# A change to a kernel

A Trainium2 kernel in raw Bass. Each change is traced through the code before it is run; then its result is given, and at the end why.

## The inputs

From the reference program:

~~~python
kernel_name = 'mk_sandwich_d2_jaxref_r8_48b1c0'
~~~

The reference program's inputs, by name, type and shape:

~~~text
L0_attn_x: float32 [2, 1024, 128]
L0_attn_mem: float32 [64, 128]
L0_attn_wq: float32 [128, 128]
L0_attn_wk: float32 [128, 128]
L0_attn_wv: float32 [128, 128]
L0_attn_wo: float32 [128, 128]
L0_attn_w1: float32 [512, 128]
L0_attn_b1: float32 [512]
L0_attn_w2: float32 [128, 512]
L0_attn_b2: float32 [128]
L0_attn_lin1: float32 [128, 128]
L0_attn_lin2: float32 [128, 128]
L0_attn_alpha: float32 []
L0_attn_theta: float32 []
L0_ffn_router_w: float32 [8, 128]
L0_ffn_Wg: float32 [8, 352, 128]
L0_ffn_Wu: float32 [8, 352, 128]
L0_ffn_Wd: float32 [8, 128, 352]
L1_attn_Wd_q_w: float32 [128, 64]
L1_attn_Wd_q_b: float32 [64]
L1_attn_Wu_q_w: float32 [64, 128]
L1_attn_Wu_q_b: float32 [128]
L1_attn_Wq_r_w: float32 [64, 128]
L1_attn_Wq_r_b: float32 [128]
L1_attn_Wk_r_w: float32 [128, 128]
L1_attn_Wk_r_b: float32 [128]
L1_attn_Wd_kv_w: float32 [128, 64]
L1_attn_Wd_kv_b: float32 [64]
L1_attn_Wu_k_w: float32 [64, 128]
L1_attn_Wu_k_b: float32 [128]
L1_attn_Wu_v_w: float32 [64, 128]
L1_attn_Wu_v_b: float32 [128]
L1_attn_Wo_w: float32 [128, 128]
L1_attn_Wo_b: float32 [128]
L1_ffn_W_r: float32 [128, 128]
L1_ffn_W_k: float32 [128, 128]
L1_ffn_W_v: float32 [128, 128]
L1_ffn_mu_r: float32 [128]
L1_ffn_mu_k: float32 [128]
~~~

## The kernel

This version passes the check below. Parts that the changes do not touch are left out, as marked.

~~~python
from contextlib import ExitStack
import numpy as np
import concourse.bass as bass
from concourse import mybir
F32 = mybir.dt.float32
BF16 = mybir.dt.bfloat16
U32 = mybir.dt.uint32
ALU = mybir.AluOpType
ACT = mybir.ActivationFunctionType
AX = mybir.AxisListType
P = 128
B, S, D = 2, 1024, 128
# ... lines 13 to 16 left out
TOK = B * S
# ... lines 18 to 21 left out
KW = P + WIN
PADC = P * (T0 + 1)
E, TOPK, I = 8, 2, 352
NH1, DH1 = 16, 8
DC = 64
NB = 512
# ... lines 28 to 38 left out
    at, out = 0, {}
# ... lines 40 to 45 left out
        self.sem, self.n = sem, 0
    def add(self, ins):
        self.n += 1
        ins.then_inc(self.sem, 1)
        return self.n
def build(nc, packA, packB, packC, x_in, mem, out):
# ... lines 52 to 55 left out
    with ctx:
        def sb(name, shape, dt=F32, c=ctx):
            return c.enter_context(nc.sbuf_tensor(name, shape, dt))
        def sem(name):
            return ctx.enter_context(nc.semaphore(name))
# ... lines 61 to 63 left out
        def w(name):
            for off, t in held:
                if name in off:
                    a, n = off[name]
                    return t[:, a:a + n]
# ... lines 69 to 74 left out
        ps = ctx.enter_context(nc.psum_tensor("ps", [P, 8, NB], F32))
# ... lines 76 to 84 left out
        XNT = sb("XNT", [P, TOK])
# ... lines 86 to 117 left out
def residual_norm(nc, sems, ident, ps, X, Y, mv, XNT, epsc, number, out=None):
    NJ = TT // 4
    with ExitStack() as c:
        def sb(name, shape, dt=F32):
            return c.enter_context(nc.sbuf_tensor("r%d_" % number + name, shape, dt))
# ... lines 123 to 205 left out
                        ins.then_inc(sems["turned"], 1)
# ... lines 207 to 214 left out
def first_layer(nc, sem, w, ident, idb, ps, X, Y, y_stat, epsc, WA, WB, packA, packB, x_in, mem,
                loaded_a, loaded_b, loaded_x):
    SCALE = 1.0 / float(np.sqrt(DH0).astype(np.float32))
    with ExitStack() as c0:
        def sb(name, shape, dt=F32):
            return c0.enter_context(nc.sbuf_tensor(name, shape, dt))
# ... lines 221 to 225 left out
        with ExitStack() as c:
            def sbi(name, shape, dt=F32):
                return c.enter_context(nc.sbuf_tensor(name, shape, dt))
# ... lines 229 to 241 left out
            mem_in, dve_done, var_ready, std_ready = (sem("mem_in"), sem("l0_dve_done"), sem("l0_var_ready"),
                                                      sem("l0_std_ready"))
            x_padded = sem("x_padded")
            xn_ready, turned, xt_ready = sem("l0_xn_ready"), sem("l0_turned"), sem("l0_xt_ready")
            qk_ready, q_out, k_out, v_ready, v_out = (sem("qk_ready"), sem("q_out"), sem("k_out"), sem("v_ready"),
# ... lines 247 to 250 left out
            with nc.Block() as block:
# ... lines 252 to 277 left out
                def _(dve):
                    chain = Count(dve_done)
# ... lines 280 to 298 left out
                    dve.wait_ge(dve_done, chain.add(dve.tensor_copy(b1h[:, 0, :], b1)))
                    chain.add(dve.tensor_copy(b1s[0:1, :], b1h[0:1, 0, :]))
                    dve.wait_ge(dve_done, chain.add(dve.tensor_tensor(b1t[:, 0, :], b1, b1h[:, 0, :], ALU.subtract)))
                    dve.wait_ge(dve_done, chain.add(dve.tensor_copy(b1h[:, 1, :], b1t[:, 0, :])))
                    chain.add(dve.tensor_copy(b1s[32:33, :], b1h[32:33, 1, :]))
                    dve.wait_ge(dve_done, chain.add(dve.tensor_tensor(b1t[:, 1, :], b1t[:, 0, :], b1h[:, 1, :], ALU.subtract)))
                    dve.wait_ge(dve_done, chain.add(dve.tensor_copy(b1s[64:65, :], b1t[64:65, 1, :])))
                    dve.wait_ge(dve_done, chain.add(dve.tensor_scalar(nwoT[:, :], w("woT"), -1.0, None, ALU.mult)))
                @block.scalar
                def _(act):
# ... lines 309 to 311 left out
                    act.activation(std[:, :, :], mv[:, :, 1:2], ACT.Sqrt, bias=epsc[:, :]).then_inc(std_ready, 1)
                    for j in range(5):
                        act.wait_ge(turned, j + 1)
                        n = NB if j < 4 else P
                        act.activation(XT[:, NPM + NB * j:NPM + NB * j + n], ps[:, j % 2, 0:n], ACT.Copy).then_inc(xt_ready, 1)
                    act.wait_ge(loaded_a, 16)
                    for j in range(5):
                        n = NB if j < 4 else PADC - 4 * NB
                        act.wait_ge(qk_ready, 2 * j + 1)
                        act.activation(QT[:, NB * j:NB * j + n], ps[:, 2 + j % 2, 0:n], ACT.Copy).then_inc(q_out, 1)
                        act.wait_ge(qk_ready, 2 * j + 2)
# ... lines 323 to 327 left out
                    for j in range(5):
                        act.wait_ge(v_ready, j + 1)
                        m = min(4, T0 + 1 - 4 * j)
                        act.activation(V[:, 4 * j:4 * j + m, :],
                                       ps[:, 6 + j % 2, 0:m * P].rearrange("p (t d) -> p t d", d=P),
                                       ACT.Copy).then_inc(v_out, 1)
                    act.wait_ge(v_out, 5)
                @block.tensor
                def _(pe):
                    pe.wait_ge(loaded_a, 16)
                    pe.wait_ge(mem_in, 32)
                    for t in range(T0):
# ... lines 340 to 343 left out
                        if t % 4 == 3 or t == T0 - 1:
                            ins.then_inc(turned, 1)
                    pe.wait_ge(x_padded, 2)
                    for j in range(5):
# ... lines 348 to 352 left out
                        pe.matmul(ps[:, 2 + j % 2, 0:n], w("wqT"), XT[:, NB * j:NB * j + n], start=True, stop=True).then_inc(qk_ready, 1)
                        pe.matmul(ps[:, 4 + j % 2, 0:n], w("wkT"), XT[:, NB * j:NB * j + n], start=True, stop=True).then_inc(qk_ready, 1)
# ... lines 355 to 375 left out
            SB = (0, 1)
            OB, ZB, HB, EB = 2, 3, 4, 5
            with nc.Block() as block:
                @block.tensor
                def _(pe):
                    pe.wait_ge(cast, 4)
                    for s in range(T0 + 2):
                        t, g, l = s, s - 1, s - 2
                        if t < T0:
# ... lines 385 to 388 left out
                            for k in range(2):
                                dst = ps[:, SB[k], 0:2 * KW]
# ... lines 391 to 393 left out
                            ins.then_inc(q["s_ready"], 1)
# ... lines 395 to 448 left out
                def _(act):
                    for s in range(T0 + 1):
# ... lines 451 to 456 left out
                        if t < T0:
# ... lines 458 to 461 left out
                            for h in range(NH0):
                                act.activation(Pm[:, h, :], ps[:, SB[h // 2], KW * (h % 2):KW * (h % 2 + 1)], ACT.Exp,
                                               bias=nbias[:, h:h + 1], scale=SCALE,
# ... lines 465 to 471 left out
                        if t < T0:
# ... lines 473 to 475 left out
                            act.activation(PTB[:, :, :], ps[0:WIN, SB[1], :].rearrange("p (k n) -> p k n", k=NH0),
                                           ACT.Copy).then_inc(q["ptb_out"], 1)
                        if 0 <= g < T0:
# ... lines 479 to 481 left out
                            act.activation(errT[:, :], ps[:, EB, P:2 * P], ACT.Copy).then_inc(q["errt_ready"], 1)
                        if t < T0:
# ... lines 484 to 486 left out
                            act.activation(Osb[:, :], ps[:, OB, 0:P], ACT.Copy).then_inc(q["osb_ready"], 1)
                @block.vector
                def _(dve):
                    dve.wait_ge(x_in_ready, 16)
                    for s in range(T0 + 1):
                        t, g = s, s - 1
                        if t < T0:
                            dve.wait_ge(q["s_ready"], t + 1)
# ... lines 495 to 501 left out
                            dve.tensor_scalar(nbias[:, :], nmax[:, t % 2, :], SCALE, None, ALU.mult).then_inc(q["nbias_ready"], 1)
                        if 0 <= g < T0:
# ... lines 504 to 507 left out
                            dve.scalar_tensor_tensor(out=H2[:, :], in0=Th[:, :], scalar=1.0, in1=ps[:, ZB, :],
                                                     op0=ALU.add, op1=ALU.mult).then_inc(q["h_ready"], 1)
                            dve.wait_ge(q["h_ready"], g + 1)
                            dve.scalar_tensor_tensor(out=U[:, :], in0=Th[:, :], scalar=1.0, in1=H2[:, :],
                                                     op0=ALU.subtract, op1=ALU.mult).then_inc(q["u_done"], 1)
# ... lines 513 to 521 left out
                        if 0 <= g < T0:
# ... lines 523 to 530 left out
                            dve.scalar_tensor_tensor(out=W2[:, :], in0=Th[:, :], scalar=2.0, in1=U[:, :],
                                                     op0=ALU.mult, op1=ALU.subtract).then_inc(q["w_done"], 1)
                        if t < T0:
                            dve.wait_ge(q["osb_ready"], t + 1)
                            dve.tensor_tensor(OT[:, P * t:P * (t + 1)], Osb[:, :], ps[:, OB, P:2 * P], ALU.mult).then_inc(q["ot_ready"], 1)
                        if 0 <= g < T0:
# ... lines 537 to 541 left out
                            dve.scalar_tensor_tensor(out=dz[:, :], in0=W2[:, :], scalar=2.0, in1=ps[:, ZB, :],
                                                     op0=ALU.add, op1=ALU.mult).then_inc(q["dz_ready"], 1)
# ... lines 544 to 553 left out
def updated_mlp(nc, sem, w, ident, ps, XT, OT, dzsum, errsum, G1, G2, Y, y_stat, loaded_b):
    with ExitStack() as c:
        def sb(name, shape, dt=F32):
            return c.enter_context(nc.sbuf_tensor("um_" + name, shape, dt))
# ... lines 558 to 566 left out
        dve_done, bsum_ready, g2t_ready, g2s_ready, new_ready = (sem("um_dve_done"), sem("um_bsum_ready"),
# ... lines 568 to 570 left out
        g_psum, tanh_ready, mg_ready, turned, y_ready = (sem("um_g_psum"), sem("um_tanh_ready"), sem("um_mg_ready"),
                                                         sem("um_turned"), sem("um_y_ready"))
        a_done = sem("um_a_done")
        NJ = TOK // NB
        cols = [SM * (j // 2) + NPM + NB * (j % 2) for j in range(NJ)]
        with nc.Block() as block:
            @block.vector
            def _(dve):
                chain = Count(dve_done)
# ... lines 580 to 583 left out
                dve.wait_ge(dve_done, chain.n)
# ... lines 585 to 588 left out
                dve.wait_ge(dve_done, chain.n)
                dve.scalar_tensor_tensor(out=w1n[:, :], in0=G1, scalar=nth[:, 2:3], in1=w1k[:, :],
                                         op0=ALU.mult, op1=ALU.add).then_inc(new_ready, 1)
                dve.wait_ge(bsum_ready, 1)
                dve.scalar_tensor_tensor(out=b1n[:, :], in0=ps[:, 0, 0:HC], scalar=nth[:, 2:3], in1=b1k[:, :],
                                         op0=ALU.mult, op1=ALU.add).then_inc(new_ready, 1)
                dve.scalar_tensor_tensor(out=b2n[:, :], in0=ps[:, 0, HC:HC + 1], scalar=nth[:, 0:1], in1=b2k[:, :],
                                         op0=ALU.mult, op1=ALU.add).then_inc(new_ready, 1)
                dve.wait_ge(g2t_ready, 1)
                dve.scalar_tensor_tensor(out=w2n[:, :], in0=ps[:, 1, :], scalar=nth[:, 1:2], in1=w2k[:, :],
                                         op0=ALU.mult, op1=ALU.add).then_inc(new_ready, 1)
                for j in range(NJ):
# ... lines 601 to 607 left out
                    dve.scalar_tensor_tensor(out=a1[:, :], in0=t1[:, :], scalar=1.0, in1=swaT[:, :],
                                             op0=ALU.add, op1=ALU.mult).then_inc(a_done, 1)
                    dve.wait_ge(tanh_ready, 2 * j + 2)
                    dve.wait_ge(mem_ready, j + 1)
                    dve.scalar_tensor_tensor(out=a2[:, :], in0=t2[:, :], scalar=1.0, in1=memT[:, :],
                                             op0=ALU.add, op1=ALU.mult).then_inc(a_done, 1)
                    dve.wait_ge(a_done, 2 * j + 2)
                    if j:
                        dve.wait_ge(turned, j)
# ... lines 617 to 624 left out
            def _(pe):
# ... lines 626 to 643 left out
                for j in range(NJ):
# ... lines 645 to 662 left out
                    ins.then_inc(turned, 1)
# ... lines 664 to 666 left out
            def _(act):
                act.wait_ge(new_ready, 4)
                for j in range(NJ):
                    for k in range(HC):
# ... lines 671 to 673 left out
                        act.activation(hT[:, k, :], ps[:, k, :], ACT.Silu, bias=b1n[:, k:k + 1]).then_inc(h_ready, 1)
# ... lines 675 to 678 left out
                    act.activation(memT[:, :], ps[:, 4, :], ACT.Identity, bias=b2n[:, :]).then_inc(mem_ready, 1)
# ... lines 680 to 683 left out
                    act.wait_ge(turned, j + 1)
# ... lines 685 to 687 left out
def wait(eng, sem, value):
    if isinstance(value, int) and value <= 0:
        return
    eng.wait_ge(sem, value)
def experts(nc, sem, w, ident, ps, XNT, Y, y_stat, loaded_b, WC, packC, loaded_c):
    with ExitStack() as c:
        def sb(name, shape, dt=F32):
            return c.enter_context(nc.sbuf_tensor("ex_" + name, shape, dt))
# ... lines 696 to 699 left out
        dve_done, logits_ready, d_ready, e_ready = sem("ex_dve_done"), sem("ex_logits_ready"), sem("ex_d_ready"), sem("ex_e_ready")
        with nc.Block() as block:
            @block.sync
            def _(sp):
                sp.dma_start(WC[:, :], packC).then_inc(loaded_c, 16)
            @block.tensor
            def _(pe):
                pe.wait_ge(loaded_b, 16)
                for t in range(TT):
                    ins = pe.matmul(ps[:, 0, E * t:E * (t + 1)], XNT[:, P * t:P * (t + 1)], w("routerT"), start=True, stop=True)
# ... lines 710 to 715 left out
            def _(dve):
                chain = Count(dve_done)
                def then(ins):
                    dve.wait_ge(dve_done, chain.add(ins))
                dve.wait_ge(logits_ready, 1)
                then(dve.tensor_copy(L[:, :, :], ps[:, 0, 0:TT * E].rearrange("p (t e) -> p t e", e=E)))
                for t in range(TT):
                    n = chain.add(dve.max(M8[:, t, :], L[:, t, :]))
                dve.wait_ge(dve_done, n)
                for t in range(TT):
                    n = chain.add(dve.max_index(I8[:, t, :], M8[:, t, :], L[:, t, :]))
                then(dve.tensor_tensor(dd[:, :, :], M8[:, :, 1:2], M8[:, :, 0:1], ALU.subtract))
                dve.nop().then_inc(d_ready, 1)
                dve.wait_ge(e_ready, 1)
                then(dve.tensor_scalar(dn[:, :, :], ee[:, :, :], 1.0, None, ALU.add))
                then(dve.reciprocal(w1[:, :, :], dn[:, :, :]))
                then(dve.tensor_tensor(w2[:, :, :], ee[:, :, :], w1[:, :, :], ALU.mult))
                then(dve.tensor_copy(IF[:, :, :], I8[:, :, 0:2]))
                no = w("expert_no").unsqueeze(1).to_broadcast([P, TT, E])
                for k, (cc, CC, ww) in enumerate(((c1, C1, w1), (c2, C2, w2))):
                    then(dve.tensor_tensor(cc[:, :, :], IF[:, :, k:k + 1].to_broadcast([P, TT, E]), no, ALU.is_equal))
                    then(dve.tensor_tensor(CC[:, :, :], cc[:, :, :], ww[:, :, :].to_broadcast([P, TT, E]), ALU.mult))
                then(dve.tensor_tensor(COMB[:, :, :], C1[:, :, :], C2[:, :, :], ALU.add))
        NJ, NC = TOK // NB, E * I // P
# ... lines 740 to 744 left out
        ct_psum, ct_out, comb_out, cb_ready, gu_ready, silu_ready, cw_ready, mixed, h_ready, down_done, yt_out, turned, y_out = (
            sem("ex_" + n) for n in ("ct_psum ct_out comb_out cb_ready gu_ready silu_ready cw_ready mixed h_ready down_done yt_out "
                                     "turned y_out").split())
# ... lines 748 to 762 left out
        with nc.Block() as block:
            @block.tensor
            def _(pe):
                pe.transpose(ps[:, TB, 0:P], COMB[:, :, :].rearrange("p t e -> p (t e)"), ident).then_inc(ct_psum, 1)
                def gate_up(i, ch):
                    n = NC * i + ch
                    x = XNT[:, bass.ds(NB * i, NB)]
# ... lines 770 to 773 left out
                def down(i, ch):
                    wait(pe, h_ready, NC * i + ch + 1)
                    if ch == 0:
                        wait(pe, yt_out, i)
                    pe.matmul(ps[:, YB, :], wd[:, D * ch:D * (ch + 1)], h[:, ch % 2, :], start=(ch == 0),
                              stop=(ch == NC - 1)).then_inc(down_done, 1)
                def turn(i):
# ... lines 781 to 786 left out
                    ins.then_inc(turned, 1)
                def body(i, first):
                    for ch in range(NC):
                        gate_up(i, ch)
                        if ch >= 2:
                            down(i, ch - 2)
                        elif not first:
                            down(i - 1, NC + ch - 2)
# ... lines 795 to 800 left out
                for ch in (NC - 2, NC - 1):
                    down(NJ - 1, ch)
                turn(NJ - 1)
            @block.scalar
            def _(act):
                act.wait_ge(ct_psum, 1)
                act.activation(combT[:, :], ps[:, TB, 0:P], ACT.Copy).then_inc(ct_out, 1)
                def sum_out(i):
                    wait(act, down_done, NC * (i + 1))
                    wait(act, turned, i)
                    act.activation(yT[:, :], ps[:, YB, :], ACT.Copy).then_inc(yt_out, 1)
                def y_of(i):
                    wait(act, turned, i + 1)
                    act.activation(Y[:, bass.ds(4 * i, 4), :], ps[:, TB, :].rearrange("p (t d) -> p t d", d=D),
                                   ACT.Copy).then_inc(y_out, 1)
# ... lines 816 to 831 left out
            def _(pool):
                def body(i):
                    for ch in range(NC):
# ... lines 835 to 839 left out
                        pool.tensor_tensor(cw[:, ch % 2, :], sg[:, ch % 2, :], CB[:, e, :], ALU.mult).then_inc(cw_ready, 1)
# ... lines 841 to 844 left out
            def _(dve):
                def body(i, first, last):
                    for ch in range(NC):
                        n = NC * i + ch
                        _, rest = owners(ch)
                        wait(dve, cw_ready, n + 1)
                        if rest:
                            e, a, b = rest
                            wait(dve, silu_ready, n + 1)
                            wait(dve, cb_ready, 16 * (E * i + e + 1))
                            dve.tensor_tensor(cw[a:b, ch % 2, :], sg[a:b, ch % 2, :], CB[a:b, e, :], ALU.mult).then_inc(mixed, 1)
# ... lines 856 to 858 left out
                        dve.tensor_tensor(h[:, ch % 2, :], cw[:, ch % 2, :], ps[:, UB + ch % 4, :], ALU.mult).then_inc(h_ready, 1)
# ... lines 860 to 864 left out
                                    y_stat.results(dve, j)
                body(0, True, False)
                with dve.Fori(1, NJ - 1) as i:
                    body(i, False, False)
                body(NJ - 1, False, True)
                dve.wait_ge(y_out, NJ)
                y_stat.block(dve, Y, NJ - 1)
                y_stat.wait_all(dve)
            @block.sync
            def _(sp):
                sp.wait_ge(ct_out, 1)
                for j in range(NJ):
                    sp.dma_start(comb[j, :, :, :].rearrange("e t p -> t e p"), combT[4 * E * j:4 * E * (j + 1), :]).then_inc(comb_out, 16)
                sp.wait_ge(comb_out, 16 * NJ)
                def body(i):
                    for e in range(E):
                        wait(sp, cb_ready, 16 * (E * i + e))
                        wait(sp, h_ready, NC * (i - 1) + last_chunk(e) + 1)
                        src = comb[bass.ds(i, 1), e, :, :].rearrange("o t p -> (o t p)")
                        sp.dma_start(CB[:, e, :], src.partition_broadcast(P)).then_inc(cb_ready, 16)
                for i in range(NJ):
                    body(i)
                sp.wait_ge(cb_ready, 16 * E * NJ)
def second_attention(nc, sem, w, ident, idb, ps, XNT, Y, y_stat, loaded_c):
    NG = B * NH1 // 4
    KC = S // P
    SCALE = 1.0 / float(np.sqrt(np.float32(NH1 + DC + DC)))
    NR, MR = 9 * DH1, 96
    KR = MR + 3
    NQ = 3
    with ExitStack() as c0:
        def sb(name, shape, dt=F32):
            return c0.enter_context(nc.sbuf_tensor("sa_" + name, shape, dt))
        VA = sb("VA", [P, NG, KC, 4, DH1 + 1])
        ATT = sb("ATT", [P, B, KC, 4, 4 * DH1])
# ... lines 900 to 909 stand in the diff
                sp.wait_ge(st_ready, 2 * (IT * (g - NQ + 1) + 3))
            for i in range(3):
                for j in range(3):
                    r = DH1 * (3 * i + j)
                    for dst, parts, k in ((QS, parts_q, i), (KS, parts_k, j)):
                        src = parts[g, k, :, :] if isinstance(g, int) else parts[bass.ds(g, 1), k, :, :].rearrange("o f n -> (o f) n")
                        sp.dma_start(dst[r:r + DH1, bass.ds(g % NQ, 1), :, :].rearrange("d o h n -> d (o h) n"),
                                     src.rearrange("(h d) n -> d h n", d=DH1)).then_inc(stacked, 16)
# ... lines 918 to 993 stand in the diff
                            ins = dve.tensor_tensor(VA[:, 4 * b:4 * b + 4, kc + n, :, 0:DH1],
                                                    ps[:, 7, P * n:P * (n + 1)].rearrange("p (g h d) -> p g h d", h=4, d=DH1),
                                                    w("b_uv_row").rearrange("p (g h d) -> p g h d", h=4, d=DH1), ALU.add)
# ... lines 997 to 1002 stand in the diff
                    for j in range(NJ):
                        b, pos = j // 2, slice(NB * (j % 2), NB * (j % 2 + 1))
                        for k, parts in enumerate((parts_q, parts_k)):
# ... lines 1006 to 1027 stand in the diff
        def items(last):
            out = []
            for s in range(SLOTS):
                out.append(("scores", s // 4, s % 4))
                if s == 1:
                    out.append(("maxima", 0, 3))
                if s in (10, 18, 26) and not last:
                    out.append(("maxima", 1, s // 8 - 1))
            return out
        def item_count(g, k, half=1):
            return 2 * (IT * g + 3 + k) + half + 1
        def slot_count(g, s, half=1, last=False):
            return item_count(g, items(last).index(("scores", s // 4, s % 4)), half)
        def maxima_item(g, h):
            if h == 3:
                return item_count(g, 2)
            if isinstance(g, int) and g == 0:
                return 2 * (h + 1)
            return item_count(g - 1, items(False).index(("maxima", 1, h)))
        def sums_in_slot(s):
            if s == 0:
                return [(1, KC - 2, 3)]
            if s in (1, 2):
                return [(1, KC - 1, 2 * s - 2), (1, KC - 1, 2 * s - 1)]
            if s in (6, 7, 8):
                return [(0, 0, s - 6)]
            if s == 9:
                return [(0, 0, 3), (0, 1, 0)]
            return [(0, (s - 5) // 4, (s - 5) % 4)] if s > 9 else []
# ... lines 1057 to 1082 stand in the diff
                        wait(pe, stacked, 16 * NSTACK * (g + 1))
                    wait(pe, smax_done, SLOTS * g + x - 1)
                    for n in range(2):
                        ins = pe.matmul(ps[:, 2 * (x % 2) + n, :], QS[0:MR, bass.ds(par, 1), h, P * qt:P * (qt + 1)].rearrange("p o n -> p (o n)"),
                                        KS[0:MR, bass.ds(par, 1), h, NB * n:NB * (n + 1)].rearrange("p o n -> p (o n)"),
                                        start=True, stop=True)
                    ins.then_inc(s_ready, 1)
                def maxima_rows(g, h, at):
                    wait(pe, ms_ready, 4 * g + h + 1)
                    for n in range(2):
                        wait(pe, st_used, at + n - 2)
                        for qt in range(4 * n, 4 * n + 4):
                            ins = pe.matmul(ps[0:KR, ST + n, P * (qt % 4):P * (qt % 4 + 1)], MS[:, h % 2, qt, :], idb[:, :],
                                            start=True, stop=True)
                        ins.then_inc(st_ready, 1)
                def key_scores(g, kc, h, at):
                    par = g % NQ
                    if kc == 0:
                        wait(pe, st_used, maxima_item(g, h))
                    for n in range(2):
                        wait(pe, st_used, at + n - 2)
                        pe.matmul(ps[:, ST + n, :], KS[0:KR, bass.ds(par, 1), h, P * kc:P * (kc + 1)].rearrange("p o n -> p (o n)"),
                                  QS[0:KR, bass.ds(par, 1), h, NB * n:NB * (n + 1)].rearrange("p o n -> p (o n)"),
                                  start=True, stop=True).then_inc(st_ready, 1)
                def values(g, kc, q, last=False):
                    if q == 0:
                        wait(pe, st_used, slot_count(g, 4 * kc + 3, 1, last))
                    if kc == 0:
                        wait(pe, vg_ready, g + 1)
                        wait(pe, rd_ready, 4 * (g - 1) + (4 if q > 1 else 2))
                    for h in range(4):
                        ins = pe.matmul(ps[32 * h:32 * (h + 1), PV + q // 2, NQR * (q % 2):NQR * (q % 2 + 1)], VG[:, kc, h, :],
                                        PR[:, kc % 2, h, NQR * q:NQR * (q + 1)], start=(kc == 0 and q % 2 == 0),
                                        stop=(kc == KC - 1), tile_position=(0, 32 * h), skip_group_check=True)
                    ins.then_inc(pv_done, 1)
                def turn(g, n):
                    wait(pe, ou_ready, 2 * g + n + 1)
                    for qt in range(4):
                        ins = pe.transpose(ps[:, PV + n, P * qt:P * (qt + 1)], OU[:, NB * n + P * qt:NB * n + P * (qt + 1)], ident)
                    ins.then_inc(turned, 1)
                def body(g, first, last):
                    s = 0
                    for k, (kind, kc, h) in enumerate(items(last)):
# ... lines 1126 to 1138 left out
                for h in range(4):
                    for qt in range(KC):
                        row_scores(0, KC * h + qt)
# ... lines 1142 to 1147 left out
                values(NG - 1, KC - 2, 3, True)
                for q in range(4):
                    values(NG - 1, KC - 1, q, True)
                for n in range(2):
                    turn(NG - 1, n)
            @block.scalar
            def _(act):
                def rows_out(g, h, at):
                    for n in range(2):
                        act.wait_ge(st_ready, at + n)
                        act.activation(QS[MR:KR, bass.ds(g % NQ, 1), h, NB * n:NB * (n + 1)], ps[MR:KR, ST + n, :].unsqueeze(1),
                                       ACT.Copy).then_inc(st_used, 1)
                def sums_out(g, n):
                    wait(act, pv_done, SLOTS * g + 4 * (KC - 1) + 2 * (n + 1))
                    act.activation(OU[:, NB * n:NB * (n + 1)], ps[:, PV + n, :], ACT.Copy).then_inc(ou_ready, 1)
                def body(g, first, last):
                    s = 0
                    for k, (kind, kc, h) in enumerate(items(last)):
                        at = item_count(g, k, 0)
                        if kind == "maxima":
                            rows_out(g + kc, h, at)
                            continue
                        for n in range(2):
                            act.wait_ge(st_ready, at + n)
                            wait(act, pv_done, SLOTS * g + 4 * (kc - 2) + 2 * (n + 1))
                            act.activation(PR[:, kc % 2, h, NB * n:NB * (n + 1)], ps[:, ST + n, :], ACT.Exp,
                                           scale=SCALE).then_inc(st_used, 1)
                        if s in (2, 3) and not first:
                            sums_out(g - 1, s - 2)
                        s += 1
                for h in range(3):
                    rows_out(0, h, 2 * h + 1)
                body(0, True, False)
                with act.Fori(1, NG - 1) as g:
                    body(g, False, False)
                body(NG - 1, False, True)
                for n in range(2):
# ... lines 1185 to 1191 stand in the diff
                    if qt == 0:
                        wait(dve, small_done, 4 * (4 * g + h) - 12)
                    dve.tensor_reduce(MX[:, h, qt, :], ps[:, 2 * (x % 2):2 * (x % 2) + 2, :], AX.X, ALU.max).then_inc(smax_done, 1)
                def split_maxima(g, h):
                    par, base = h % 2, 4 * (4 * g + h)
                    wait(dve, smax_done, SLOTS * g + KC * (h + 1))
                    if not (isinstance(g, int) and g == 0 and h < 2):
                        wait(dve, st_ready, maxima_item(g, h - 2) if h >= 2 else maxima_item(g - 1, h + 2))
                    dve.tensor_reduce(NM[:, :], MX[:, h, :, :], AX.X, ALU.max, negate=True).then_inc(small_done, 1)
                    dve.wait_ge(small_done, base + 1)
                    dve.tensor_copy(MS[:, par, :, MR:MR + 1], NM[:, :].unsqueeze(2)).then_inc(small_done, 1)
                    dve.wait_ge(small_done, base + 2)
                    dve.tensor_tensor(R1[:, :].unsqueeze(2), NM[:, :].unsqueeze(2), MS[:, par, :, MR:MR + 1], ALU.subtract).then_inc(small_done, 1)
                    dve.wait_ge(small_done, base + 3)
                    dve.tensor_copy(MS[:, par, :, MR + 1:MR + 2], R1[:, :].unsqueeze(2)).then_inc(small_done, 1)
                    dve.wait_ge(small_done, base + 4)
                    dve.tensor_tensor(MS[:, par, :, MR + 2:MR + 3], R1[:, :].unsqueeze(2), MS[:, par, :, MR + 1:MR + 2],
                                      ALU.subtract).then_inc(ms_ready, 1)
                def divide(g, n):
                    wait(dve, turned, 2 * g + n + 1)
                    sums = ps[:, PV + n, :].rearrange("p (q h d) -> p q h d", h=4, d=32)
                    rd = RD[:, 4 * n:4 * n + 4, :].unsqueeze(3)
                    dve.reciprocal(rd, sums[:, :, :, DH1:DH1 + 1]).then_inc(rd_ready, 1)
                    dve.wait_ge(rd_ready, 4 * g + 2 * n + 1)
                    dve.tensor_tensor(ATT[:, bass.ds(g // 4, 1), 4 * n:4 * n + 4, bass.ds(g % 4, 1), :].rearrange("p o q r (h d) -> p (o q r) h d", h=4),
                                      sums[:, :, :, 0:DH1], rd.to_broadcast([P, 4, 4, DH1]), ALU.mult).then_inc(rd_ready, 1)
                def body(g, first, last):
                    for x in range(SLOTS):
                        if not last:
                            row_maxima(g + 1, x)
                            if x % KC == KC - 1:
                                split_maxima(g + 1, x // KC)
                        if x in (4, 5) and not first:
                            divide(g - 1, x - 4)
                for x in range(SLOTS):
                    row_maxima(0, x)
                    if x % KC == KC - 1:
                        split_maxima(0, x // KC)
# ... lines 1230 to 1235 left out
                dve.wait_ge(rd_ready, 4 * NG)
        attT = sb("attT", [P, 2, 4, P])
        t_ready, t_out, o_ready, y_ready = sem("so_t_ready"), sem("so_t_out"), sem("so_o_ready"), sem("so_y_ready")
        with nc.Block() as block:
            @block.tensor
            def _(pe):
                for j in range(TT // 4):
                    wait(pe, t_out, j - 1)
                    for n in range(4):
                        b, qt = (4 * j + n) // KC, (4 * j + n) % KC
# ... lines 1246 to 1253 left out
            def _(act):
                for j in range(TT // 4):
                    act.wait_ge(t_ready, j + 1)
                    wait(act, o_ready, j - 1)
                    act.activation(attT[:, j % 2, :, :], ps[:, j % 2, :].rearrange("p (t d) -> p t d", d=P), ACT.Copy).then_inc(t_out, 1)
# ... lines 1259 to 1267 left out
def channel_mix(nc, sem, w, ident, ps, XNT, Y, y_stat):
    NJ = TOK // NB
    with ExitStack() as c:
        def sb(name, shape, dt=F32):
            return c.enter_context(nc.sbuf_tensor("cm_" + name, shape, dt))
# ... lines 1273 to 1277 left out
        rk_ready, r_out, k_out, ka_ready, v_ready, o_ready, turned, y_ready = (
            sem("cm_" + n) for n in "rk_ready r_out k_out ka_ready v_ready o_ready turned y_ready".split())
        with nc.Block() as block:
            @block.vector
            def _(dve):
                dve.tensor_scalar(om[:, 0:1], w("mu_r"), -1.0, 1.0, ALU.mult, ALU.add).then_inc(one_minus, 1)
                dve.tensor_scalar(om[:, 1:2], w("mu_k"), -1.0, 1.0, ALU.mult, ALU.add).then_inc(one_minus, 1)
                dve.wait_ge(one_minus, 2)
                dve.wait_ge(zero, 4)
                for b in range(B):
                    for n, dst in enumerate((pr, pk)):
                        dve.tensor_scalar(dst[:, S * b + 1:S * (b + 1)], XNT[:, S * b:S * (b + 1) - 1], om[:, n:n + 1], None,
                                          ALU.mult).then_inc(shifted, 1)
                for b in range(B):
                    for h in range(2):
                        a = S * b + NB * h
                        dve.wait_ge(shifted, 2 * (b + 1))
                        for mu, p, x in (("mu_r", pr, xr), ("mu_k", pk, xk)):
                            dve.scalar_tensor_tensor(out=x[:, a:a + NB], in0=XNT[:, a:a + NB], scalar=w(mu), in1=p[:, a:a + NB],
                                                     op0=ALU.mult, op1=ALU.add).then_inc(mixed, 1)
                for j in range(NJ):
                    dve.wait_ge(k_out, j + 1)
                    wait(dve, v_ready, j - 1)
                    dve.tensor_tensor(ka[:, j % 2, :], kr[:, j % 2, :], kr[:, j % 2, :], ALU.mult).then_inc(ka_ready, 1)
                    dve.wait_ge(v_ready, j + 1)
                    dve.wait_ge(r_out, j + 1)
                    wait(dve, turned, j - 1)
                    dve.tensor_tensor(o[:, j % 2, :], r[:, j % 2, :], ps[:, 4 + j % 2, :], ALU.mult).then_inc(o_ready, 1)
# ... lines 1306 to 1312 left out
            def _(pool):
                for b in range(B):
                    for dst in (pr, pk):
                        pool.memset(dst[:, S * b:S * b + 1], 0.0).then_inc(zero, 1)
            @block.tensor
            def _(pe):
# ... lines 1319 to 1325 left out
                for j in range(NJ):
# ... lines 1327 to 1335 left out
                    ins.then_inc(turned, 1)
            @block.scalar
            def _(act):
                for j in range(NJ):
# ... lines 1340 to 1344 left out
                    act.wait_ge(turned, j + 1)
                    act.activation(Y[:, 4 * j:4 * j + 4, :], ps[:, 6 + j % 2, :].rearrange("p (t d) -> p t d", d=D),
                                   ACT.Copy).then_inc(y_ready, 1)
# ... lines 1348 to 1356 left out
def _layout(x):
# ... lines 1358 to 1388 left out
    cos, sin = np.cos(angle).astype(np.float32), np.sin(angle).astype(np.float32)
    sin_signed = np.repeat(sin.T, 2, axis=0)
    sin_signed[0::2] = -sin_signed[0::2]
    q = {k[8:]: v for k, v in g.items() if k.startswith("L1_attn_")}
    cc = {
        "Wdown": np.concatenate([q["Wd_q_w"], q["Wd_kv_w"]], 1),
        "Wuq": low(q["Wu_q_w"]), "Wqr": low(q["Wq_r_w"]), "Wqr_sw": low(q["Wq_r_w"][:, pair]),
        "Wuk": high(q["Wu_k_w"]), "Wkr": q["Wk_r_w"], "Wkr_sw": q["Wk_r_w"][:, pair], "Wuv": high(q["Wu_v_w"]),
        "b_down": col(np.concatenate([q["Wd_q_b"], q["Wd_kv_b"]])), "b_uq": col(q["Wu_q_b"]), "b_qr": col(q["Wq_r_b"]),
        "b_qr_sw": col(q["Wq_r_b"][pair]), "b_uk": col(q["Wu_k_b"]), "b_kr": col(q["Wk_r_b"]), "b_kr_sw": col(q["Wk_r_b"][pair]),
        "b_uv_row": rows(q["Wu_v_b"]), "WoL1": q["Wo_w"], "b_o_row": rows(q["Wo_b"]),
        "cos": np.repeat(cos.T, 2, axis=0), "sin": sin_signed,
# ... lines 1401 to 1406 left out
    seen = (k > r) & (k <= r + WIN)
# ... lines 1408 to 1424 left out
~~~

## The check

Each version is built for the chip and then run in the instruction-level simulator with its race detector on. The run must end, and the outputs must be finite and agree with the reference within bounds. A version can fail by a data race, a semaphore race, a deadlock, NaN or inf, wrong values, a read of memory that it has not written, or a refusal by the build. The simulator fills memory that was never written with NaN and refuses most reads of bytes that still belong to an earlier tile. The race detector takes semaphore waits and drains, with what follows from them, as order. Queue order serves between TensorE's matmuls and transposes, except in the row-tile case below; on another engine it does not order a compute instruction's write after an earlier compute instruction's read, whatever the distance. It also counts as data races, when nothing orders them, two engines on one PSUM bank and 32-partition quadrant, reads included; two matmuls from different row tiles of one tiling mode into one bank and quadrant; and two Pool instructions in which different Q7 cores both read or both write the same 16 partitions, the cores being counted from each operand's start partition. A wait on an engine's compute instruction covers its earlier compute instructions. Most reads of SBUF or PSUM bytes last written under another tensor's name are refused, padding included.

## Change 1, to the kernel above

~~~diff
--- before.py
+++ after.py
@@ -900,10 +900,16 @@
         parts_q = nc.dram_tensor("parts_q", [NG, 3, 4 * DH1, S], BF16, kind="Internal").ap()
         parts_k = nc.dram_tensor("parts_k", [NG, 3, 4 * DH1, S], BF16, kind="Internal").ap()
         QS, KS = sb("QS", [P, NQ, 4, S], BF16), sb("KS", [P, NQ, 4, S], BF16)
-        rows_set, parts_out, att_ready = sem("sa_rows_set"), sem("sa_parts_out"), sem("sa_att_ready")
-        stacked, st_ready = sem("sa_stacked"), sem("sm_st_ready")
+        rows_set, parts_out = sem("sa_rows_set"), (sem("sa_parts_out0"), sem("sa_parts_out1"))
+        VG = sb("VG", [P, KC, 4, 32])
+        MS = sb("MS", [P, 2, KC, KR], BF16)
+        stacked, st_ready, zeroed = sem("sa_stacked"), sem("sm_st_ready"), sem("sm_zeroed")
         NSTACK = 2 * 9
         IT = 4 * KC + 4
+        def stack_rows(pool, n):
+            for k, (dst, a, b, value) in enumerate(((QS, 64, MR, 0.0), (KS, 64, MR, 0.0), (KS, MR, KR, 1.0))):
+                pool.wait_ge(rows_set, 1 + 3 * n + k)
+                pool.memset(dst[a:b, n, :, :], value).then_inc(rows_set, 1)
         def stack(sp, g):
             wait(sp, stacked, 16 * NSTACK * g)
             if not (isinstance(g, int) and g < NQ):
@@ -918,76 +924,96 @@
         with ExitStack() as c:
             def sbi(name, shape, dt=F32):
                 return c.enter_context(nc.sbuf_tensor("sp_" + name, shape, dt))
-            CT = sbi("CT", [P, NB])
-            r1, r2, r3, qk = (sbi(n, [P, NB]) for n in ("r1", "r2", "r3", "qk"))
-            rest = sbi("rest", [P, NB])
-            SPL = sbi("SPL", [P, 2, 3, NB], BF16)
-            ct_psum, ct_ready, q_psum, k_psum, v_psum, q_read, k_read, v_read, dve_done, split = (
-                sem("sp_" + n) for n in "ct_psum ct_ready q_psum k_psum v_psum q_read k_read v_read dve_done split".split())
+            CT = sbi("CT", [P, 2, NB])
+            r1, r2, r3 = (sbi(n, [P, NB]) for n in ("r1", "r2", "r3"))
+            qk, rest = sbi("qk", [P, 2, NB]), sbi("rest", [P, 2, NB])
+            SPL = sbi("SPL", [P, 2, 2, 3, NB], BF16)
+            ct_psum, ct_ready, q_psum, k_psum, v_psum, q_read, k_read, v_read, dve_done = (
+                sem("sp_" + n) for n in "ct_psum ct_ready q_psum k_psum v_psum q_read k_read v_read dve_done".split())
+            qk_ready, first_part, rest_ready, second_part, split = (
+                sem("sp_" + n) for n in "qk_ready first_part rest_ready second_part split".split())
             NJ = TOK // NB
             with nc.Block() as block:
                 @block.gpsimd
                 def _(pool):
                     pool.memset(VA[:, :, :, :, DH1:DH1 + 1], 1.0).then_inc(rows_set, 1)
-                    k = 0
-                    for n in range(NQ):
-                        for dst, a, b, value in ((QS, 64, MR, 0.0), (KS, 64, MR, 0.0), (KS, MR, KR, 1.0)):
-                            k += 1
-                            pool.wait_ge(rows_set, k)
-                            pool.memset(dst[a:b, n, :, :], value).then_inc(rows_set, 1)
+                    stack_rows(pool, 0)
+                    pool.wait_ge(rows_set, 4)
+                    pool.memset(VG[:, :, :, :], 0.0).then_inc(zeroed, 1)
+                    pool.memset(MS[:, :, :, :], 0.0).then_inc(zeroed, 1)
+                    pool.wait_ge(zeroed, 2)
                 @block.tensor
                 def _(pe):
+                    def down(j):
+                        wait(pe, ct_ready, j)
+                        pe.matmul(ps[:, 0, :], w("Wdown"), XNT[:, NB * j:NB * (j + 1)], start=True, stop=True).then_inc(ct_psum, 1)
                     pe.wait_ge(loaded_c, 16)
+                    down(0)
                     for j in range(NJ):
-                        x = XNT[:, NB * j:NB * (j + 1)]
-                        wait(pe, ct_ready, j)
-                        pe.matmul(ps[:, 0, :], w("Wdown"), x, start=True, stop=True).then_inc(ct_psum, 1)
+                        x, ct = XNT[:, NB * j:NB * (j + 1)], CT[:, j % 2, :]
+                        if j + 1 < NJ:
+                            down(j + 1)
+                        pe.wait_ge(ct_ready, j + 1)
+                        wait(pe, q_read, j)
+                        for n, name in ((2, "Wqr"), (3, "Wqr_sw"), (1, "Wuq")):
+                            ins = pe.matmul(ps[:, n, :], w(name), ct, start=True, stop=True)
+                        ins.then_inc(q_psum, 1)
                         wait(pe, k_read, j)
                         pe.matmul(ps[:, 5, :], w("Wkr"), x, start=True, stop=True)
                         pe.matmul(ps[:, 6, :], w("Wkr_sw"), x, start=True, stop=True)
-                        pe.wait_ge(ct_ready, j + 1)
-                        wait(pe, q_read, j)
-                        for n, name in ((2, "Wqr"), (3, "Wqr_sw"), (1, "Wuq")):
-                            ins = pe.matmul(ps[:, n, :], w(name), CT[:, :], start=True, stop=True)
-                        ins.then_inc(q_psum, 1)
-                        pe.matmul(ps[:, 4, :], w("Wuk"), CT[:, :], start=True, stop=True).then_inc(k_psum, 1)
+                        pe.matmul(ps[:, 4, :], w("Wuk"), ct, start=True, stop=True).then_inc(k_psum, 1)
                         wait(pe, v_read, j)
                         for n in range(4):
-                            ins = pe.matmul(ps[:, 7, P * n:P * (n + 1)], CT[:, P * n:P * (n + 1)], w("Wuv"), start=True, stop=True)
+                            ins = pe.matmul(ps[:, 7, P * n:P * (n + 1)], CT[:, j % 2, P * n:P * (n + 1)], w("Wuv"), start=True, stop=True)
                         ins.then_inc(v_psum, 1)
                 @block.scalar
                 def _(act):
+                    def compressed(j):
+                        act.wait_ge(ct_psum, j + 1)
+                        wait(act, v_psum, j - 1)
+                        act.activation(CT[:, j % 2, :], ps[:, 0, :], ACT.Identity, bias=w("b_down")).then_inc(ct_ready, 1)
+                    compressed(0)
                     for j in range(NJ):
-                        act.wait_ge(ct_psum, j + 1)
-                        wait(act, v_psum, j)
-                        act.activation(CT[:, :], ps[:, 0, :], ACT.Identity, bias=w("b_down")).then_inc(ct_ready, 1)
+                        if j + 1 < NJ:
+                            compressed(j + 1)
+                        for k in range(2):
+                            u = 2 * j + k
+                            act.wait_ge(qk_ready, u + 1)
+                            wait(act, parts_out[j % 2], 16 * 8 * (j // 2))
+                            act.activation(SPL[:, j % 2, k, 0, :], qk[:, u % 2, :], ACT.Copy).then_inc(first_part, 1)
+                            act.wait_ge(rest_ready, u + 1)
+                            act.activation(SPL[:, j % 2, k, 1, :], rest[:, u % 2, :], ACT.Copy).then_inc(second_part, 1)
                 @block.vector
                 def _(dve):
                     chain = Count(dve_done)
-                    def then(ins):
-                        dve.wait_ge(dve_done, chain.add(ins))
+                    def third_part(u):
+                        dve.wait_ge(second_part, u + 1)
+                        dve.tensor_tensor(SPL[:, (u // 2) % 2, u % 2, 2, :], rest[:, u % 2, :], SPL[:, (u // 2) % 2, u % 2, 1, :],
+                                          ALU.subtract).then_inc(split, 1)
                     dve.wait_ge(rows_set, 1)
                     for j in range(NJ):
                         pos = slice(NB * (j % 2), NB * (j % 2 + 1))
                         cos, sin = w("cos")[:, pos], w("sin")[:, pos]
                         for k, (bank, psum, read, bs) in enumerate((((1, 2, 3), q_psum, q_read, ("b_uq", "b_qr", "b_qr_sw")),
                                                                     ((4, 5, 6), k_psum, k_read, ("b_uk", "b_kr", "b_kr_sw")))):
+                            u = 2 * j + k
                             dve.wait_ge(psum, j + 1)
+                            wait(dve, qk_ready, u)
                             chain.add(dve.scalar_tensor_tensor(out=r1[:, :], in0=ps[:, bank[1], :], scalar=w(bs[1]), in1=cos,
                                                                op0=ALU.add, op1=ALU.mult))
-                            then(dve.scalar_tensor_tensor(out=r2[:, :], in0=ps[:, bank[2], :], scalar=w(bs[2]), in1=sin,
-                                                          op0=ALU.add, op1=ALU.mult))
-                            ins = dve.scalar_tensor_tensor(out=r3[:, :], in0=ps[:, bank[0], :], scalar=w(bs[0]), in1=r1[:, :],
-                                                           op0=ALU.add, op1=ALU.add)
-                            ins.then_inc(read, 1)
+                            n = chain.add(dve.scalar_tensor_tensor(out=r2[:, :], in0=ps[:, bank[2], :], scalar=w(bs[2]), in1=sin,
+                                                                   op0=ALU.add, op1=ALU.mult))
+                            dve.wait_ge(dve_done, n - 1)
+                            dve.scalar_tensor_tensor(out=r3[:, :], in0=ps[:, bank[0], :], scalar=w(bs[0]), in1=r1[:, :],
+                                                     op0=ALU.add, op1=ALU.add).then_inc(read, 1)
                             dve.wait_ge(read, j + 1)
-                            then(dve.tensor_tensor(qk[:, :], r3[:, :], r2[:, :], ALU.add))
-                            wait(dve, parts_out, 16 * 8 * j)
-                            then(dve.tensor_copy(SPL[:, k, 0, :], qk[:, :]))
-                            then(dve.tensor_tensor(rest[:, :], qk[:, :], SPL[:, k, 0, :], ALU.subtract))
-                            then(dve.tensor_copy(SPL[:, k, 1, :], rest[:, :]))
-                            dve.tensor_tensor(SPL[:, k, 2, :], rest[:, :], SPL[:, k, 1, :], ALU.subtract).then_inc(split, 1)
-                            dve.wait_ge(split, 2 * j + k + 1)
+                            wait(dve, first_part, u - 1)
+                            dve.tensor_tensor(qk[:, u % 2, :], r3[:, :], r2[:, :], ALU.add).then_inc(qk_ready, 1)
+                            if u:
+                                third_part(u - 1)
+                            dve.wait_ge(first_part, u + 1)
+                            wait(dve, split, u - 1)
+                            dve.tensor_tensor(rest[:, u % 2, :], qk[:, u % 2, :], SPL[:, j % 2, k, 0, :], ALU.subtract).then_inc(rest_ready, 1)
                         dve.wait_ge(v_psum, j + 1)
                         b, kc = j // 2, 4 * (j % 2)
                         for n in range(4):
@@ -997,6 +1023,8 @@
                             if n < 3:
                                 chain.add(ins)
                         ins.then_inc(v_read, 1)
+                    third_part(2 * NJ - 1)
+                    dve.wait_ge(split, 2 * NJ)
                     dve.wait_ge(v_read, NJ)
                 @block.sync
                 def _(sp):
@@ -1006,22 +1034,22 @@
                             sp.wait_ge(split, 2 * j + k + 1)
                             for g in range(4):
                                 sp.dma_start(parts[4 * b + g, :, :, pos].rearrange("i f n -> f i n"),
-                                             SPL[4 * DH1 * g:4 * DH1 * (g + 1), k, :, :]).then_inc(parts_out, 16)
+                                             SPL[4 * DH1 * g:4 * DH1 * (g + 1), j % 2, k, :, :]).then_inc(parts_out[j % 2], 16)
                         if j == 1:
-                            sp.wait_ge(parts_out, 16 * 8 * 2)
+                            sp.wait_ge(parts_out[0], 16 * 8)
+                            sp.wait_ge(parts_out[1], 16 * 8)
                             sp.wait_ge(rows_set, 1 + 3)
                             stack(sp, 0)
-                    sp.wait_ge(parts_out, 16 * 8 * NJ)
-        VG = sb("VG", [P, KC, 4, 32])
+                    for k in range(2):
+                        sp.wait_ge(parts_out[k], 16 * 8 * NJ // 2)
         PR = sb("PR", [P, 2, 4, S])
         OU = sb("OU", [P, S])
         MX = sb("MX", [P, 4, KC, 2])
         NM, R1, R2 = sb("NM", [P, KC]), sb("R1", [P, KC]), sb("R2", [P, KC])
-        MS = sb("MS", [P, 2, KC, KR], BF16)
         RD = sb("RD", [P, KC, 4])
         (st_used, pv_done, s_ready, smax_done, ms_ready, vg_ready, ou_ready, turned, small_done,
-         rd_ready, zeroed) = (sem("sm_" + n) for n in
-                              "st_used pv_done s_ready smax_done ms_ready vg_ready ou_ready turned small_done rd_ready zeroed".split())
+         rd_ready) = (sem("sm_" + n) for n in
+                              "st_used pv_done s_ready smax_done ms_ready vg_ready ou_ready turned small_done rd_ready".split())
         SLOTS = 4 * KC
         ST, PV = 4, 6
         NQR = S // 4
@@ -1057,26 +1085,26 @@
         with nc.Block() as block:
             @block.sync
             def _(sp):
-                sp.wait_ge(rows_set, 1 + 3 * NQ)
                 for g in range(1, NQ):
+                    sp.wait_ge(rows_set, 1 + 3 * (g + 1))
                     stack(sp, g)
                 with sp.Fori(NQ, NG) as g:
                     stack(sp, g)
             @block.gpsimd
             def _(pool):
-                pool.memset(VG[:, :, :, :], 0.0).then_inc(zeroed, 1)
-                pool.memset(MS[:, :, :, :], 0.0).then_inc(zeroed, 1)
-                pool.wait_ge(zeroed, 2)
                 def values(g):
                     wait(pool, pv_done, SLOTS * g)
                     pool.tensor_copy(VG[:, :, :, 0:DH1 + 1],
                                      VA[:, bass.ds(g, 1), :, :, :].rearrange("p o k h d -> p (o k) h d")).then_inc(vg_ready, 1)
                 values(0)
+                pool.wait_ge(vg_ready, 1)
+                for n in range(1, NQ):
+                    stack_rows(pool, n)
+                pool.wait_ge(rows_set, 1 + 3 * NQ)
                 with pool.Fori(1, NG) as g:
                     values(g)
             @block.tensor
             def _(pe):
-                pe.wait_ge(zeroed, 2)
                 def row_scores(g, x):
                     h, qt, par = x // KC, x % KC, g % NQ
                     if x == 0:
@@ -1185,7 +1213,6 @@
                     sums_out(NG - 1, n)
             @block.vector
             def _(dve):
-                dve.wait_ge(zeroed, 2)
                 def row_maxima(g, x):
                     h, qt = x // KC, x % KC
                     wait(dve, s_ready, SLOTS * g + x + 1)
~~~

### Trace

1. Hunks in order.
 - Hunk 1: `parts_out` becomes two semaphores, `att_ready` goes, `VG`, `MS` and `zeroed` move ahead of the split block, and `stack_rows` is new.
 - Hunk 2: `CT`, `qk`, `rest` and `SPL` are doubled. Pool sets only slot n=0, then clears VG and MS. PE issues `down(j+1)` early. ACT takes parts 0 and 1 of the split, DVE the rest.
 - Hunk 3: tail `third_part` and a `split` wait.
 - Hunk 4: DMAs read `SPL[..., j % 2, k]`; the waits use the two semaphores.
 - Hunk 5: second block, where slots 1 and 2 are set by Pool, SP waits per g, and PE's `zeroed` wait goes.
 - Hunk 6: DVE's `zeroed` wait goes.

2. Space. sp_ holds CT 4096, r1..r3 6144, qk 4096, rest 4096 and SPL 2·2·3·512·2 = 12288, so 30720 bytes. It is released before PR (2·4·1024·4 = 32768) and OU (4096) are taken. VG (4096) and MS (3168) now stand beneath both. The second phase holds the same tensors as before and remains the larger, so the peak does not grow. Semaphores: a net four more; the total is not printed.

3. Bank 0 and CT. PE: `down(0)`, then at j=0 `down(1)` after `wait(pe, ct_ready, j)` with 1, that is after ACT has read bank 0. ACT's `compressed(1)` writes CT[1]. `compressed(2)` writes CT[0] after `wait(act, v_psum, j - 1)` = 1, and v_psum 1 is PE's last read of CT[0] at j=0, covering its earlier ones. `compressed(3)` waits v_psum 2, likewise for CT[1]. PE's use at j waits `ct_ready` j+1. No bank is touched by two engines at once here.

4. Banks 1 to 7. q banks are rewritten after `q_read` j, raised by the r3 instruction, which follows the r1 and r2 reads on DVE; a wait on it covers them. k banks use `k_read`, bank 7 `v_read`. The q and k matmuls swap order, and DVE takes q first, which suits that.

5. r1, r2, r3 are single; does DVE overwrite them under an earlier read? r1 is read by r3, whose completion is awaited by `dve.wait_ge(read, j + 1)`. r2 and r3 are read by qk(u-1), awaited by `wait(dve, qk_ready, u)` before r1(u). The new `dve.wait_ge(dve_done, n - 1)`: r1 gets n-1, r2 gets n, so at u=0 the wait is 1 and r1 has landed before r3 reads it. The adds come from one engine in order, so only r1's add reaches n-1 first. qk reads r2: the wait on `read` covers r2 as an earlier DVE instruction.

6. qk[u%2]. Readers at u-2 are ACT's first copy and DVE's rest(u-2). `wait(dve, first_part, u - 1)` covers ACT; at u=2 that is 1. For rest(u-2), the wait on qk_ready u names qk(u-1), which DVE executes after rest(u-2). Both are closed.

7. rest[u%2]. Readers at u-2 are ACT's second copy and third_part(u-2). `wait(dve, split, u - 1)` means third_part(u-2) finished, and that one waited second_part u-1. At u=2, split 1 comes from third_part(0), issued at u=1, so the value is reachable.

8. SPL. ACT writes [j%2,k,0] after parts_out[j%2] ≥ 128·(j//2): j=2 waits for 128 on sem 0, exactly the eight DMAs of j=0. DMAs of j=2 come only after split 5, which needs that ACT write, so no other increment can meet the wait. At k=1 the same value is already known to hold. DVE's earlier read of part 0 by rest(u-4) is ordered through split and the DMA. Part 2 is written by DVE after second_part, which follows ACT's wait. Each DMA waits split 2j+k+1; third_part(u) itself waited for ACT's parts 0 and 1. The source [32,3,512] agrees with the destination's three dims.

9. Is there a cycle? DVE u=0: qk(0), first_part 1 from ACT, rest(0). ACT then second_part 1. DVE u=1: qk(1), third_part(0), first_part 2, rest(1). third_part(1) falls at u=2, after q_psum 2. PE j=1 needs ct_ready 2 (given by ACT at j=0), q_read 1, k_read 1 and v_read 1; all come from DVE j=0. ACT at j=1 starts with `compressed(2)`, needing ct_psum 3 (PE's first act at j=1) and v_psum 1. At j=2, `compressed(3)` needs ct_psum 4, where PE waits ct_ready 3, already given, and v_psum 2. ACT u=4 waits sem 0 at 128: split 2 came at DVE u=2. ACT u=6 waits sem 1 at 128: split 4 comes at DVE u=4. SP's detour for `stack(sp, 0)` needs rows_set 4, and Pool waits on nobody there. Last trip: third_part(7) after the loop brings split to 8, and SP's final waits are 16·8·4//2 = 256 each, 16 DMAs on each semaphore. It ends.

10. Pool in the split block. rows_set goes 1 (VA), then 2, 3, 4, each memset waiting for the one before. Start partitions 64 and 96 give other Q7 cores than start 0, so VG's clear must be held: `pool.wait_ge(rows_set, 4)` holds it. VG and MS both start at partition 0, so each core keeps its own partitions. `pool.wait_ge(zeroed, 2)` ends the stream.

11. Do PE and DVE lose order against the clears? Their waits are gone, but Pool finishes both clears before leaving the block. That a block's end joins the engines is what `values(0)` already rests on: it reads VA, written by DVE, with only `dve.wait_ge(v_read, NJ)` before the end. So VG's columns 9..31 and MS's columns 0..95 are written, under their own names, before any read.

12. Second block's Pool: values(0), then vg_ready 1, then stack_rows(1) waiting 4, 5, 6 and stack_rows(2) waiting 7, 8, 9, then 10 before the loop. Changes of core mapping are all separated. SP waits 1+3·2 = 7 for g=1 and 10 for g=2, so the zeros in rows 64..95 land before the DMA writes rows 64..71. PE reads slot 1 after `stacked` 16·18·2, hence after KS's ones in rows 96..98. Concurrent reads never touch the slot being set, and ACT's `rows_out` writes QS rows 96..98, which these memsets never touch in QS.

13. Removed `att_ready`: no printed line uses it, and the left-out ones cannot be judged. New ACT operands are SBUF fp32 to SBUF bf16 copies, legal; the residuals are taken from the stored bf16 value, so the split stays exact whatever the rounding of the first part.

14. Weighing: nothing found stays open. The riskiest new access is ACT's rewrite of `SPL[:, j % 2, k, 0, :]` at j=2 under the DMAs of j=0; `wait(act, parts_out[j % 2], 16 * 8 * (j // 2))` closes it. The removed `zeroed` waits come next, closed by `pool.wait_ge(zeroed, 2)` before the block's end. The forecast is a pass.

Verdict before the run: it passes the check (chance of passing: 90 in 100).

### Result

The version passed the check.

## Why change 1 passed

A near version failed with a data race:

~~~text
RaceCondition: Serialization hazard (Pool instruction with Q7 core 4 writing SBUF partitions 64-79 then Pool instruction with Q7 core 0 writing SBUF partitions 64-79): the earlier instruction is Pool instruction #152 and engine Pool is only synchronized with Pool instructions through #151 when the current instruction issues; two Q7 cores both reading, or both writing, the same 16 SBUF partitions at the same time can corrupt data and hang the Pool engine (seen on trn2 hardware). Make the Pool engine wait for the earlier instruction's completion before it issues the current one.
Earlier instruction:
[cut]
~~~

From that version to this one:

~~~diff
--- before.py
+++ after.py
@@ -901,5 +901,5 @@
         parts_k = nc.dram_tensor("parts_k", [NG, 3, 4 * DH1, S], BF16, kind="Internal").ap()
         QS, KS = sb("QS", [P, NQ, 4, S], BF16), sb("KS", [P, NQ, 4, S], BF16)
-        rows_set, parts_out, att_ready = sem("sa_rows_set"), (sem("sa_parts_out0"), sem("sa_parts_out1")), sem("sa_att_ready")
+        rows_set, parts_out = sem("sa_rows_set"), (sem("sa_parts_out0"), sem("sa_parts_out1"))
         VG = sb("VG", [P, KC, 4, 32])
         MS = sb("MS", [P, 2, KC, KR], BF16)
@@ -1098,4 +1098,5 @@
                                      VA[:, bass.ds(g, 1), :, :, :].rearrange("p o k h d -> p (o k) h d")).then_inc(vg_ready, 1)
                 values(0)
+                pool.wait_ge(vg_ready, 1)
                 for n in range(1, NQ):
                     stack_rows(pool, n)
~~~

The place most easily broken is the second block's Pool stream, where `stack_rows` for slots 1 and 2 now follows `values(0)`. That copy writes `VG` from partition 0, so Q7 core 4 writes partitions 64-79. The next memset, `dst[a:b, n, :, :]` with a = 64, starts at partition 64, so core 0 writes those same partitions. Its own wait, `rows_set` at 4, was already met in the split block and says nothing about the copy.

`pool.wait_ge(vg_ready, 1)` makes Pool wait for the copy to complete. The near version lacks that line, and its message names core 4 and then core 0 writing partitions 64-79, with Pool synchronized only through #151 while the earlier instruction is #152. The printed part of the message does not name the tensors, but the code fixes the pair as the `VG` copy and the first `QS` memset of `stack_rows(pool, 1)`: Pool had already waited for its clears by `pool.wait_ge(zeroed, 2)`, and the one wait that the repair adds is for the copy.

The rule, that two Q7 cores must not both write the same 16 partitions at once, comes from the message; it is real on trn2. The Trainium skill's GPSIMD page adds that consecutive Pool instructions are no barrier between cores. Later changes of start partition are held by the waits on `rows_set` from 5 to 10.

The trace in hindsight. The forecast was right. Step 12 decided it: it sets `vg_ready` 1 between `values(0)` and `stack_rows(1)` and finds the changes of core mapping separated, though it does not say which partitions two cores would share. Recounted: 30720 bytes, four more semaphores, `rows_set` 4 to 10, 128 and 256 on the two `parts_out` semaphores. Step 14 ranks the `SPL` rewrite as riskiest; the near run shows the Pool order failing once its wait is gone. Step 11 rests on a block's end joining the engines, argued from the passing code; the pass settles in the simulator that the removed `zeroed` waits were not needed. The semaphore total in step 2 and the uses of `att_ready` in step 13 rest on unprinted lines, and the successful build settles both.

To carry over. When Pool work on a partition range starting at 64 is moved behind a Pool instruction starting at partition 0, check for a wait or an explicit drain that covers that instruction's completion; a wait on a semaphore value already reached before that instruction does not cover it.
